# A change to a kernel

A Trainium2 kernel in raw Bass. Each change is traced through the code before it is run; then its result is given, and at the end why.

## The inputs

From the reference program:

~~~python
kernel_name = 'mk_decoder_postln_d1_seqx_r8_f287f1'
~~~

The reference program's inputs, by name, type and shape:

~~~text
x: float32 [32, 64, 128]
ctx_1024: float32 [32, 64, 128]
L0_attn_wq_sem: float32 [128, 64]
L0_attn_wk_sem: float32 [128, 64]
L0_attn_wq_geo: float32 [128, 64]
L0_attn_wk_geo: float32 [128, 64]
L0_attn_wv: float32 [128, 128]
L0_attn_wo: float32 [128, 128]
L0_attn_k_sem_null: float32 [64]
L0_attn_k_geo_null: float32 [64]
L0_attn_v_null: float32 [128]
L0_xattn_Wq: float32 [128, 128]
L0_xattn_bq: float32 [128]
L0_xattn_Wk: float32 [128, 128]
L0_xattn_bk: float32 [128]
L0_xattn_Wv: float32 [128, 128]
L0_xattn_bv: float32 [128]
L0_xattn_Wo: float32 [128, 128]
L0_xattn_bo: float32 [128]
L0_ffn_W1: float32 [8, 128, 512]
L0_ffn_b1: float32 [8, 512]
L0_ffn_W2: float32 [8, 512, 128]
L0_ffn_b2: float32 [8, 128]
L0_ffn_Wr: float32 [128, 8]
L0_ffn_br: float32 [8]
~~~

## The kernel

This version passes the check below. Parts that the changes do not touch are left out, as marked.

~~~python
from contextlib import ExitStack
import numpy as np
import concourse.bass as bass
from concourse import mybir
ALU = mybir.AluOpType
ACT = mybir.ActivationFunctionType
AX = mybir.AxisListType
F32 = mybir.dt.float32
BF16 = mybir.dt.bfloat16
I32 = mybir.dt.int32
U32 = mybir.dt.uint32
P = 128
B, T, D = 32, 64, 128
H, HD = 16, 8
E, F = 8, 512
NT = B * T // P
BPT = P // T
EPS = 1e-5
STRIPS, HPS = 4, 4
FC = F // P
SLOTS = (NT * P + E * (P - 1)) // P
PAD_ROWS = NT + 1
REGION = PAD_ROWS * P
ROW = D + 2
NO_TOKEN = 1 << 20
WROW = F + FC
SCALE = 0.5
RING = 6
PAIR = 2 * (HD + 1)
KW = T + 1
EXT = D + E
UCOLS = E + 2 * BPT * 4
CHUNK = 3
CONSTS = [("ident", 128), ("cos8", 8), ("sin4", 4), ("strip_head", 4), ("causal", T),
# ... lines 35 to 41 left out
NCONST = _at
FIRST_CONSTS, SECOND_CONSTS = COL["center"][0], COL["tap_of"][0]
def routed_at(t):
    return max(t + 2, 5 + t // 2)
class Group:
    def __init__(self, n, first, size):
        self.n, self.first, self.size = n, first, size
        self.tiles, self.span = range(first, first + size), slice(first, first + size)
        self.ready = routed_at(first + size - 1)
        self.parts = (size + 1) // 2
        self.more = self.parts - 1
        self.mixed_at = self.ready + (2 if self.ready + 1 >= NT else 3)
        self.wide_before = 0
    def part(self, k):
        return slice(self.first + 2 * k, min(self.first + 2 * k + 2, self.first + self.size))
GROUPS = [Group(0, 0, 4), Group(1, 4, 4), Group(2, 8, 2), Group(3, 10, 2), Group(4, 12, 2), Group(5, 14, 2)]
for _g in GROUPS[1:]:
    _g.wide_before = GROUPS[_g.n - 1].wide_before + (GROUPS[_g.n - 1].parts > 1)
LAST = GROUPS[-1]
STEPS = LAST.mixed_at + LAST.more + 4
def due(step, lag):
    return [g for g in GROUPS if g.ready + lag == step]
def due_mixed(step, lag):
    return [g for g in GROUPS if g.mixed_at + g.more + lag == step]
def first_mixed_in(step):
    return [g for g in GROUPS if g.mixed_at == step]
def second_mixed_in(step):
    return [g for g in GROUPS if g.more and g.mixed_at + 1 == step]
def routed_in(step):
    return [t for t in range(NT) if routed_at(t) == step]
class Tile:
# ... lines 73 to 75 left out
    def __add__(self, k):
        return Tile(self.c + k, self.i, self.U)
    def ring(self, size):
        return self.c % size
    def turn(self, size):
        return self.c // size if self.i is None else self.i * (self.U // size) + self.c // size
def run_steps(eng, step, total, U, tail):
    looped = (total - tail) // U
    with eng.Fori(0, looped) as i:
# ... lines 85 to 88 left out
def decoder_layer(nc, a, out):
    with ExitStack() as ctx:
        def sb(name, shape, dt=F32):
            return ctx.enter_context(nc.sbuf_tensor(name, shape, dt))
        def sem(name):
            return ctx.enter_context(nc.semaphore(name))
        rows_dram = nc.dram_tensor("token_rows", (E * REGION + P, ROW), F32, kind="Internal").ap()
        ps = ctx.enter_context(nc.psum_tensor("ps", [P, 8, 512], F32))
# ... lines 97 to 99 left out
        zero_col, exp_first = sb("zero_col", [P, 1]), sb("exp_first", [P, 1])
# ... lines 101 to 110 left out
        def const(name, parts=P):
            lo, hi = COL[name]
            return consts[0:parts, lo:hi]
# ... lines 114 to 123 left out
        routed = sb("routed", [P, NT, UCOLS])
# ... lines 125 to 152 left out
        gelu_first = sb("gelu_first", [P, 1])
# ... lines 154 to 158 left out
        S = {name: sem(name) for name in """
# ... lines 160 to 177 left out
        X_LOADS = [(0, 1), (1, 2), (2, 3), (3, 4), (4, 8), (8, 12), (12, 16)]
# ... lines 179 to 187 left out
            def load(self, first, n=RING):
                regs = [self.regs[(first.c + k) % RING] for k in range(n)]
                self.eng.reg_load(regs, self.table[0:1, bass.ds(first.n, n)])
# ... lines 191 to 196 left out
        strips_ps = ps[:, 0:STRIPS, 0:HPS * KW].rearrange("p s (h k) -> p s h k", k=KW)
        turned_ps = ps[:, 4, :]
        wo_ps, routed_ps = ps[:, 5, 256:384], ps[:, 5, 384:512]
        attn_ps, free6 = ps[:, 6, 0:H * (HD + 1)], ps[:, 6, 144:512]
        qkT_ps, v_ps, attnT_ps = ps[:, 7, 0:256], ps[:, 7, 256:384], ps[:, 7, 384:512]
        counts_ps = ps[:, 2, 0:E]
        def proj_ps(t):
            return ps[:, {1: 6, 2: 4}.get(t, 5), 0:256]
        def alone(step):
            return step >= NT
        def late(g):
            return alone(g.ready + 1)
        def mean_ps(g):
# ... lines 210 to 213 left out
        def ranks_ps(g):
            return ps[:, 3, 0:E * g.size] if alone(g.mixed_at + g.more + 2) else free6[:, 304:304 + E * g.size]
        def scale_routed(eng, ops, g):
            eng.wait_ge(S["rstd_ready"], g.n + 1)
            eng.wait_ge(S["routed_ready"], g.ready - routed_at(0) + 1)
            ops.tensor_tensor(x1[:, g.span, D:], routed[:, g.span, :], rstd[:, 0, g.span].unsqueeze(2).to_broadcast([P, g.size, UCOLS]),
                              ALU.mult).then_inc(S["scaled_ready"], 1)
        def taps(eng, ops, g):
            eng.wait_ge(S["m_exp"], g.n + 1)
            shape = [P, g.size, 8, 8]
            ops.tensor_tensor(w_taps[:, 0:g.size, :, :], w_tok[:, g.span, :].unsqueeze(2).to_broadcast(shape),
                              const("tap_of").rearrange("p (r c) -> p r c", c=8).unsqueeze(1).to_broadcast(shape),
                              ALU.mult).then_inc(S["taps_ready"], 1)
        def circulants(eng, ops, g):
            eng.wait_ge(S["perm_ready"], g.n + 1)
            eng.wait_ge(S["m_rec"], g.n + 1)
            ops.tensor_tensor(w_norm[:, g.span, :], w_perm[:, g.span, :],
                              w_rec[:, g.span].unsqueeze(2).to_broadcast([P, g.size, 8]), ALU.mult).then_inc(S["wnorm_ready"], 1)
            eng.wait_ge(S["wnorm_ready"], g.n + 1)
            shape = [P, g.size, 16, 8]
            ops.tensor_tensor(circ[:, g.span, :].rearrange("p t (a r) -> p t a r", r=8),
                              const("band").rearrange("p (a r) -> p a r", r=8).unsqueeze(1).to_broadcast(shape),
                              w_norm[:, g.span, :].unsqueeze(2).to_broadcast(shape), ALU.mult).then_inc(S["circ_ready"], 1)
# ... lines 237 to 305 left out
        def _(pool):
# ... lines 307 to 311 left out
            def k_blocks(t):
                pool.wait_ge(S["qkT_ready"], t + 1)
                r = t % 2
                src = qkT[:, r, P:2 * P].rearrange("p (b k) -> p b k", b=BPT).unsqueeze(2).to_broadcast([P, BPT, HPS, T])
                m = const("strip_head").unsqueeze(1).unsqueeze(3).to_broadcast([P, BPT, HPS, T])
                nc.gpsimd.tensor_tensor(k4[:, r, :, :, 0:T], src, m, ALU.mult).then_inc(S["k4_ready"], 1)
            def null_values(t):
                pool.wait_ge(S["null_e_ready"], t + 1)
                if t >= 2:
                    pool.wait_ge(S["attn_w"], t - 1)
                r = t % 2
                nc.gpsimd.tensor_tensor(null_v[:, r, :].rearrange("p (h w) -> p h w", w=HD + 1),
                                        null_e[:, r, :].unsqueeze(2).to_broadcast([P, H, HD + 1]),
                                        vnull[:, :].rearrange("p (h w) -> p h w", w=HD + 1), ALU.mult).then_inc(S["null_v_ready"], 1)
            def inverse_std(g):
                pool.wait_ge(S["eps_ready"], g.n + 1)
                nc.gpsimd.tensor_tensor(rstd[:, 0, g.span], var_eps[:, 0, g.span], const("minus_half")[:, g.span], ALU.pow).then_inc(S["rstd_ready"], 1)
            def second_inverse_std(g):
                pool.wait_ge(S["squared"], g.first + g.size)
                nc.gpsimd.tensor_scalar(var_eps[:, 1, g.span], square_sum[:, g.span], 1.0 / D, EPS, ALU.mult, ALU.add).then_inc(S["eps2_ready"], 1)
                pool.wait_ge(S["eps2_ready"], g.n + 1)
                nc.gpsimd.tensor_tensor(rstd[:, 1, g.span], var_eps[:, 1, g.span], const("minus_half")[:, g.span], ALU.pow).then_inc(S["rstd2_ready"], 1)
            def context_bias(c):
                pool.wait_ge(S["cw_taken"], c + 1)
                cw_c = cw[:, CHUNK * c:min(CHUNK * c + CHUNK, NT), :]
                nc.gpsimd.tensor_tensor(cw_c, cw_c, bvo[:, :].unsqueeze(1).to_broadcast(list(cw_c.shape)), ALU.add).then_inc(S["cw_ready"], 1)
            def scatter(g):
                pool.wait_ge(S["slots_ready"], g.n + 1)
                pool.wait_ge(S["gate_ready"], g.n + 1)
                pool.wait_ge(S["x2_ready"], g.first + g.size)
                for t in g.tiles:
                    pool.indirect_dma_start(out=rows_dram, out_offset=bass.IndirectOffsetOnAxis(ap=slots[:, t:t + 1], axis=0),
                                            in_=rows[:, t, :], in_offset=None, bounds_check=E * REGION - 1,
                                            oob_is_err=False).then_inc(S["scattered"], 16)
            nc.gpsimd.memset(pad_rows[:, :, 0:D + 1], 0.0).then_inc(S["pads_made"], 1)
            nc.gpsimd.memset(pad_rows[:, :, D + 1:D + 2].bitcast(I32), NO_TOKEN).then_inc(S["pads_made"], 1)
            rope_add(0)
            rope_add(1)
            pool.wait_ge(S["consts_in"], 16)
            k_blocks(0)
            rope_add(2)
            k_blocks(1)
            k_blocks(2)
            pool.wait_ge(S["vnull_ready"], 1)
            for t in range(STEPS):
                for g in due(t, 1):
                    inverse_std(g)
                for g in due_mixed(t, 1):
                    second_inverse_std(g)
                for g in due(t, 1):
                    if not late(g):
                        scale_routed(pool, nc.gpsimd, g)
                if t + 3 < NT:
                    rope_add(t + 3)
                if t < NT:
                    null_values(t)
                for g in due(t, 2):
                    if not late(g):
                        circulants(pool, nc.gpsimd, g)
                if due_mixed(t, 3) == GROUPS[0:1]:
                    pool.wait_ge(S["pads_in"], 16 * (E + 1))
                for g in due_mixed(t, 3):
                    scatter(g)
                if t + 3 < NT:
                    k_blocks(t + 3)
                if t == 2:
                    pool.wait_ge(S["wvo_ready"], 1)
                if 2 <= t and CHUNK * (t - 2) < NT:
                    context_bias(t - 2)
                if t == 3:
                    pool.wait_ge(S["late_consts_in"], 16)
                    pool.wait_ge(S["ids_in"], 16)
                    nc.gpsimd.tensor_copy(rows[:, :, D + 1:D + 2].bitcast(I32).squeeze(2), token_ids[:, :])
                for g in due(t, 1):
                    if not late(g):
                        taps(pool, nc.gpsimd, g)
            def deviation(t):
                r = t.ring(2)
                turn = count_first(pool, t.n + 1)
                pool.wait_ge(S["z_eps"], turn)
                nc.gpsimd.tensor_tensor(z_rstd[:, r, 1:2], z_rstd[:, r, 0:1], const("minus_half")[:, 0:1], ALU.pow).then_inc(S["z_rs"], 1)
            def store(t):
                q = t.ring(RING)
                turn = count_first(pool, t.n + 1)
                pool.wait_ge(S["z_ready"], turn)
                pool.indirect_dma_start(out=out, out_offset=bass.IndirectOffsetOnAxis(ap=z_token[:, q, :].bitcast(U32), axis=0),
                                        in_=z_out[:, q, :], in_offset=None, bounds_check=NT * P - 1,
# ... lines 399 to 405 left out
            for r in range(RING):
                pool.wait_ge(stored[r], 16 * ((SLOTS - 1 - r) // RING + 1))
        @block.tensor
        def _(pe):
            def project(t):
                pe.wait_ge(x_in[t], 16)
                if t >= 3:
                    pe.wait_ge(S["rope_b_done"], t)
                if t >= 7:
                    pe.wait_ge(S["wo_used"], t - 6)
                nc.tensor.matmul(proj_ps(t), xT[:, t, :], wqk[:, :], start=True, stop=True).then_inc(S["proj_done"], 1)
            def turn_qk(t):
                r = t % 4
                pe.wait_ge(S["rope_done"], t + 1)
                if t >= 1:
                    pe.wait_ge(S["v_ready"], t)
                if t >= 5:
                    pe.wait_ge(S["attnT_ready"], t - 4)
                nc.tensor.transpose(qkT_ps[:, 0:128], roped[:, r, 0:128], ident)
                nc.tensor.transpose(qkT_ps[:, 128:256], roped[:, r, 128:256], ident)
                for b in range(BPT):
                    for half in range(2):
                        heads = wv[:, :].rearrange("d (g two w) -> d two g w", two=2, w=HD)[:, half, :, :]
                        last = nc.tensor.matmul(v_ps[64 * half:64 * half + 64, b * T:(b + 1) * T], xT[:, t, b * T:(b + 1) * T],
                                                heads, start=True, stop=True)
                last.then_inc(S["v_done"], 1)
# ... lines 432 to 451 left out
            def turn_probs(t, half):
                r = t % 2
                pe.wait_ge(used[half], t + 1)
                if t + half >= 1:
                    pe.wait_ge(S["probsT_ready"], t * 2 + half)
                for c in range(4 * half, 4 * half + 4):
                    last = nc.tensor.transpose(turned_ps[:, (c % 4) * P:(c % 4 + 1) * P], probs[:, r, c * P:(c + 1) * P], ident)
                last.then_inc(S["probsT_done"], 1)
            def mix_values(t):
                r = t % 2
                pe.wait_ge(S["probsT_ready"], t * 2 + 2)
                pe.wait_ge(S["v_ready"], t + 1)
                for c in range(8):
                    for b in range(BPT):
                        at = PAIR * (8 * b + c)
                        last = nc.tensor.matmul(ps[b * T:(b + 1) * T, 6, PAIR * c:PAIR * (c + 1)], probsT[:, r, c, b * T:(b + 1) * T],
                                                v_blocks[:, t % 4, at:at + PAIR], start=True, stop=True)
                last.then_inc(S["attn_done"], 1)
            def turn_attn(t):
                pe.wait_ge(S["attn_ready"], t + 1)
                pe.wait_ge(S["v_ready"], min(t + 5, NT))
                if t >= 1:
                    pe.wait_ge(S["attnT_ready"], t)
                nc.tensor.transpose(attnT_ps, attn[:, t % 2, :], ident).then_inc(S["attnT_done"], 1)
            def project_out(t):
                pe.wait_ge(S["attnT_ready"], t + 1)
                if t >= 1:
                    pe.wait_ge(S["wo_used"], t)
                pe.wait_ge(S["rope_b_done"], min(t + 6, NT))
                nc.tensor.matmul(wo_ps, attnT[:, t, :], wo[:, :], start=True, stop=True).then_inc(S["wo_done"], 1)
            def weight_folds():
                pe.wait_ge(S["weights_in"], 48)
                pe.wait_ge(S["center_in"], 16)
                pe.wait_ge(S["cols_in"], 16)
                nc.tensor.matmul(free6[:, 0:128], xattn_w[:, 3, :], xattn_w[:, 2, :], start=True, stop=True)
                nc.tensor.matmul(free6[:, 128:256], xattn_w[:, 0, :], const("center"), start=True, stop=True)
                nc.tensor.matmul(free6[:, 256:257], xattn_w[:, 3, :], cols[:, 3:4], start=True, stop=True)
                nc.tensor.matmul(free6[:, 264:264 + E], const("center"), wr[:, :], start=True, stop=True).then_inc(S["folds1_done"], 1)
# ... lines 490 to 505 left out
            def query_bias():
# ... lines 507 to 511 left out
                last.then_inc(S["bias_done"], 1)
            def context(c, t):
                pe.wait_ge(S["ctxT_in"], 16)
                pe.wait_ge(S["wvo_ready"], 1)
                pe.wait_ge(S["probsT_ready"], 2 * t)
                for k, i in enumerate(range(CHUNK * c, min(CHUNK * c + CHUNK, NT))):
                    last = nc.tensor.matmul(turned_ps[:, k * EXT:(k + 1) * EXT], ctxT[:, i * P:(i + 1) * P], wvo[:, :], start=True, stop=True)
                last.then_inc(S["cw_done"], 1)
            def route(tiles):
                pe.wait_ge(S["x_route_ready"], 1)
                pe.wait_ge(S["a_route_ready"], 1)
                for k, t in enumerate(tiles):
                    out_t = routed_ps[:, k * UCOLS:(k + 1) * UCOLS]
                    nc.tensor.matmul(out_t, attnT[:, t, :], a_route[:, t, :], start=True, stop=False)
                    last = nc.tensor.matmul(out_t, xT[:, t, :], x_route[:, t, :], start=False, stop=True)
                last.then_inc(S["routed_done"], 1)
            def means(g):
                if alone(g.ready + 1):
                    pe.wait_ge(S["m_sub"], g.n)
                pe.wait_ge(S["bias_ready"], 1)
                out_g = mean_ps(g)
                nc.tensor.matmul(out_g, ident, mean_bias[:, g.span, :].rearrange("p t c -> p (t c)"), start=True, stop=False, skip_group_check=True)
                pe.wait_ge(S["scaled_ready"], g.n + 1)
                for b in range(BPT):
                    rows_b = slice(b * T, (b + 1) * T)
                    last = nc.tensor.matmul(out_g[rows_b, :], ones_f[rows_b, :], x1[rows_b, g.span, EXT + 8 * b:EXT + 8 * b + 8],
                                            start=False, stop=True, skip_group_check=True)
                last.then_inc(S["mean_done"], 1)
            def mix_context(g, k, done):
                if alone(g.mixed_at):
                    pe.wait_ge(S["y2_a_ready"], g.n)
                pe.wait_ge(S["cw_ready"], -(-(g.first + g.size) // CHUNK))
                pe.wait_ge(S["circ_ready"], g.n + 1)
                for j, t in enumerate(range(g.part(k).start, g.part(k).stop)):
                    last = nc.tensor.matmul(mix_ps(g, k)[:, j * EXT:(j + 1) * EXT], circ[:, t, :], cw[:, t, :], start=True, stop=True)
                last.then_inc(S[done], 1)
            def ranks(g):
                if alone(g.mixed_at + g.more + 2):
                    pe.wait_ge(S["ranks_taken"], g.n)
                pe.wait_ge(S["ranks_in"], 1)
                out_g = ranks_ps(g)
                last = nc.tensor.matmul(out_g, ones_b, region_b[:, 0:E * g.size], start=True, stop=False, skip_group_check=True)
                for t in range(g.first):
                    last = nc.tensor.matmul(out_g, ones_b, onehot[:, t:t + 1, :].to_broadcast([P, g.size, E]),
                                            start=False, stop=True, skip_group_check=True)
                if g is LAST:
                    for t in range(g.first):
                        nc.tensor.matmul(counts_ps, ones_b, onehot[:, t, :], start=(t == 0), stop=False)
                pe.wait_ge(S["onehot_ready"], g.n + 1)
                oh = onehot[:, g.span, :].rearrange("p t e -> p (t e)")
                last = nc.tensor.matmul(out_g, tri_b, oh, start=False, stop=True, skip_group_check=True)
                for s in range(1, g.size):
                    last = nc.tensor.matmul(out_g[:, E * s:], ones_b, oh[:, 0:E * (g.size - s)], start=False, stop=True, skip_group_check=True)
                last.then_inc(S["ranks_done"], 1)
                if g is LAST:
                    for t in g.tiles:
                        last = nc.tensor.matmul(counts_ps, ones_b, onehot[:, t, :], start=False, stop=(t == NT - 1))
                    last.then_inc(S["counts_done"], 1)
            def sixth_bank_read(t):
                made = {0: ("folds1_ready", 4), 1: ("folds2_ready", 2), 2: ("sk_ready", 1), 3: ("x_route_ready", 1), 4: ("a_route_ready", 1),
                        5: ("bias_ready", 1)}
                if t in made:
                    name, count = made[t]
                    pe.wait_ge(S[name], count)
                if 1 <= t < NT + 1:
                    pe.wait_ge(S["attn_ready"], t)
                for g in due(t, 1):
                    pe.wait_ge(S["m_sub"], g.n + 1)
                for g in first_mixed_in(t):
                    pe.wait_ge(S["y2_a_ready"], g.n + 1)
                for g in second_mixed_in(t):
                    pe.wait_ge(S["y2_b_ready"], g.wide_before + 1)
                for g in due_mixed(t, 2):
                    pe.wait_ge(S["ranks_taken"], g.n + 1)
# ... lines 586 to 592 left out
            pe.wait_ge(S["mask_ready"], 1)
            pe.wait_ge(S["knull_ready"], 1)
            scores(0)
            turn_qk(1)
            project(3)
            turn_qk(2)
            for t in range(STEPS):
                if 2 <= t < NT + 2:
                    turn_attn(t - 2)
                if 2 <= t and CHUNK * (t - 2) < NT:
                    context(t - 2, t)
                if t + 1 < NT:
                    scores(t + 1)
                if t == 0:
                    pe.wait_ge(S["rope_b_done"], 3)
                if t <= NT:
                    sixth_bank_read(t - 1)
                if 1 <= t < NT + 1:
                    mix_values(t - 1)
                if t == 0:
                    weight_folds()
                if t == 1:
                    centered_folds()
                if t == 2:
# ... lines 617 to 629 left out
                for g in due(t, 1):
                    means(g)
                if t == 2:
                    pe.wait_ge(S["wo_in"], 16)
                if routed_in(t - 1):
                    pe.wait_ge(S["routed_ready"], t - routed_at(0))
                if 2 <= t < NT + 2:
                    project_out(t - 2)
                if routed_in(t):
                    route(routed_in(t))
                if t + 4 < NT:
                    project(t + 4)
                if t < NT:
                    if 2 <= t and CHUNK * (t - 2) < NT:
                        pe.wait_ge(S["cw_taken"], t - 1)
                    turn_probs(t, 0)
                if t + 3 < NT:
                    turn_qk(t + 3)
                if t < NT:
                    turn_probs(t, 1)
            def gxT_ps(r):
                return ps[:, 4 + r, 0:P]
            def y_ps(r):
                return ps[:, 6 + r, 0:D]
            def hT_ps(r, c):
                return ps[:, 2 * r + c // 2, (c % 2) * P:(c % 2 + 1) * P]
# ... lines 656 to 707 left out
        def _(act):
# ... lines 709 to 712 left out
            def take_probsT(t, half):
                act.wait_ge(S["probsT_done"], t * 2 + 1 + half)
                nc.scalar.activation(probsT[:, t % 2, 4 * half:4 * half + 4, :].rearrange("p a b -> p (a b)"), turned_ps,
                                     ACT.Exp, scale=SCALE).then_inc(S["probsT_ready"], 1)
            def take_attnT(t):
                act.wait_ge(S["attnT_done"], t + 1)
                copy(attnT[:, t, :], attnT_ps).then_inc(S["attnT_ready"], 1)
            def take_qv(t):
                act.wait_ge(S["v_done"], t + 1)
                copy(qkT[:, t % 2, :], qkT_ps).then_inc(S["qkT_ready"], 1)
                for half in range(2):
                    rows_h = slice(64 * half, 64 * half + 64)
                    dst = v_blocks[rows_h, t % 4, :].rearrange("p (g w) -> p g w", w=PAIR)
                    src = v_ps[rows_h, :].rearrange("p (g w) -> p g w", w=HD)
                    last = copy(dst[:, :, half * (HD + 1):half * (HD + 1) + HD], src)
                last.then_inc(S["v_ready"], 1)
            def null_weights(t):
                act.wait_ge(used[1], t + 1)
                if t >= 2:
                    act.wait_ge(S["null_v_ready"], t - 1)
                nc.scalar.activation(null_e[:, t % 2, :], probs[:, t % 2, H * T:H * T + H], ACT.Exp, scale=SCALE).then_inc(S["null_e_ready"], 1)
            def take_context(c):
                act.wait_ge(S["cw_done"], c + 1)
                tiles = slice(CHUNK * c, min(CHUNK * c + CHUNK, NT))
                n = EXT * (tiles.stop - tiles.start)
                copy(cw[:, tiles, :].rearrange("p a b -> p (a b)"), turned_ps[:, 0:n]).then_inc(S["cw_taken"], 1)
            def first_norm(g):
                act.wait_ge(S["shift_ready"], g.n + 1)
                for t in g.tiles:
                    nc.scalar.activation(x1[:, t, 0:D], y_all[:, t, :], ACT.Identity, scale=rstd[:, 0, t:t + 1],
                                         bias=shift[:, t:t + 1]).then_inc(S["x1_ready"], 1)
            def square_sums(g, k, ready, count):
                act.wait_ge(S[ready], count)
                for t in range(g.part(k).start, g.part(k).stop):
                    nc.scalar.activation(rows[:, t, 0:D], y2[:, t, 0:D], ACT.Square, accum_out=square_sum[:, t:t + 1]).then_inc(S["squared"], 1)
            def second_norm(g):
                act.wait_ge(S["rstd2_ready"], g.n + 1)
                for t in g.tiles:
                    nc.scalar.activation(rows[:, t, 0:D], y2[:, t, 0:D], ACT.Identity, scale=rstd[:, 1, t:t + 1]).then_inc(S["x2_ready"], 1)
            def exp_means(g):
                act.wait_ge(S["m_sub"], g.n + 1)
                nc.scalar.activation(w_tok[:, g.span, :], w_tok[:, g.span, :], ACT.Exp).then_inc(S["m_exp"], 1)
            def exp_logits(g):
                act.wait_ge(S["ld_ready"], g.n + 1)
                nc.scalar.activation(lex[:, g.span, :], lg[:, g.span, :], ACT.Exp).then_inc(S["lex_ready"], 1)
            act.wait_ge(S["blocks_zero"], 1)
            take_qv(0)
            take_qv(1)
            null_weights(0)
            take_qv(2)
            for t in range(STEPS):
                if 2 <= t < NT + 2:
                    take_attnT(t - 2)
                for g in due_mixed(t, 2):
                    exp_logits(g)
                    if g is LAST:
                        nc.scalar.activation(gelu_first[:, :], zero_col[:, :], ACT.Gelu)
                for g in due(t, 2):
                    first_norm(g)
                for g in due_mixed(t, 1):
                    second_norm(g)
                if 2 <= t and CHUNK * (t - 2) < NT:
                    take_context(t - 2)
                if t < NT:
                    take_probsT(t, 0)
                if t + 3 < NT:
                    take_qv(t + 3)
                if t < NT:
                    take_probsT(t, 1)
                if t + 1 < NT:
                    null_weights(t + 1)
                for g in due(t, 1):
                    exp_means(g)
                for g in first_mixed_in(t):
                    square_sums(g, 0, "y2_a_ready", g.n + 1)
                for g in second_mixed_in(t):
                    square_sums(g, 1, "y2_b_ready", g.wide_before + 1)
            act.wait_ge(S["e_ready"], 1)
            slot_experts = SlotValues(act, "first_w1_of", e_i, E - 1)
            slot_experts.load(Tile(0))
            def load_w1(t):
                act.dma_start(w1[:, t.c, :], a["w1"][bass.ds(slot_experts.of(t) * P, P), :]).then_inc(w1_in[t.c], 16)
            for n in range(RING):
                load_w1(Tile(n))
            def take_rows(t):
                act.wait_ge(S["gxT_done"], t.n + 1)
                copy(gxT[:, t.ring(2), :], ps[:, 4 + t.ring(2), 0:P]).then_inc(S["gxT_ready"], 1)
            def gelu(t):
                r, q = t.ring(2), t.ring(RING)
# ... lines 802 to 819 left out
        def _(dve):
            v = nc.vector
            route_step = [0]
            def chained(ins, name="route"):
                route_step[0] += 1
                ins.then_inc(S["route"], 1)
                dve.wait_ge(S["route"], route_step[0])
# ... lines 827 to 852 left out
            def normalize(t):
                r = t % 2
                heads = attn_ps.rearrange("p (h w) -> p h w", w=HD + 1)
                dve.wait_ge(S["attn_done"], t + 1)
                dve.wait_ge(S["null_v_ready"], t + 1)
                v.tensor_tensor(attn_ps, attn_ps, null_v[:, r, :], ALU.add).then_inc(S["attn_w"], 1)
                dve.wait_ge(S["attn_w"], t + 1)
                v.reciprocal(rden[:, r, :], heads[:, :, HD]).then_inc(S["attn_r"], 1)
                dve.wait_ge(S["attn_r"], t + 1)
                v.tensor_tensor(attn[:, r, :].rearrange("p (h w) -> p h w", w=HD), heads[:, :, 0:HD],
                                rden[:, r, :].unsqueeze(2).to_broadcast([P, H, HD]), ALU.mult).then_inc(S["attn_ready"], 1)
            def residual(t):
                dve.wait_ge(S["wo_done"], t + 1)
                dve.wait_ge(S["proj_done"], min(t + 7, NT))
                v.tensor_tensor(y_all[:, t, :], wo_ps, x_all[:, t, :], ALU.add).then_inc(S["wo_used"], 1)
                dve.wait_ge(S["wo_used"], t + 1)
                v.bn_stats(stats[:, t, :], y_all[:, t, :]).then_inc(S["stats_ready"], 1)
# ... lines 870 to 891 left out
            def weight_folds():
                dve.wait_ge(S["folds1_done"], 1)
                dve.wait_ge(S["cols_in"], 16)
                v.tensor_copy(wvoT[:, :], free6[:, 0:128]).then_inc(S["folds1_ready"], 1)
                v.tensor_copy(wqc[:, :], free6[:, 128:256]).then_inc(S["folds1_ready"], 1)
                v.tensor_tensor(bvo_col[:, :], free6[:, 256:257], cols[:, 4:5], ALU.add).then_inc(S["folds1_ready"], 1)
                v.tensor_copy(const("wr_room"), free6[:, 264:264 + E]).then_inc(S["folds1_ready"], 1)
# ... lines 899 to 905 left out
            def context_sums(c):
                span = slice(c * B // 4, (c + 1) * B // 4)
                dve.wait_ge(S["ctxT_in"], 16)
                v.tensor_reduce(sumT[:, span], ctxT[:, :].rearrange("p (b k) -> p b k", k=T)[:, span, :], AX.X, ALU.add).then_inc(S["ctx_sums"], 1)
# ... lines 910 to 922 left out
                v.tensor_copy(a_route[:, :, E:], free6[:, 0:256].rearrange("p (t c) -> p t c", c=16)).then_inc(S["a_route_ready"], 1)
            def query_bias():
                dve.wait_ge(S["bias_done"], 1)
                v.tensor_copy(mean_bias[:, :, :], free6[:, 0:128].rearrange("p (t c) -> p t c", c=8)).then_inc(S["bias_ready"], 1)
            def take_routed(t):
                tiles = routed_in(t)
                v.tensor_copy(routed[:, tiles[0]:tiles[-1] + 1, :], routed_ps[:, 0:UCOLS * len(tiles)].rearrange("p (t c) -> p t c", c=UCOLS)).then_inc(S["routed_ready"], 1)
            def variance(g):
                dve.wait_ge(S["stats_ready"], g.first + g.size)
                for t in g.tiles:
                    v.bn_aggr(mv[:, t, :], stats[:, t, :]).then_inc(S["agg_ready"], 1)
                dve.wait_ge(S["agg_ready"], g.first + g.size)
                v.tensor_scalar(var_eps[:, 0, g.span], mv[:, g.span, 1], EPS, None, ALU.add).then_inc(S["eps_ready"], 1)
            def shifts(g):
                dve.wait_ge(S["rstd_ready"], g.n + 1)
                v.scalar_tensor_tensor(shift[:, g.span], mv[:, g.span, 0], -1.0, rstd[:, 0, g.span], ALU.mult, ALU.mult).then_inc(S["shift_ready"], 1)
            def subtract_mean_max(g):
                dve.wait_ge(S["mean_done"], g.n + 1)
                mean = mean_ps(g).rearrange("p (t c) -> p t c", c=8)
                v.tensor_reduce(w_max[:, g.span], mean, AX.X, ALU.max).then_inc(S["m_max"], 1)
                dve.wait_ge(S["m_max"], g.n + 1)
                v.tensor_tensor(w_tok[:, g.span, :], mean, w_max[:, g.span].unsqueeze(2).to_broadcast([P, g.size, 8]),
                                ALU.subtract).then_inc(S["m_sub"], 1)
            def weight_sums(g):
                dve.wait_ge(S["m_exp"], g.n + 1)
                v.tensor_reduce(w_sum[:, g.span], w_tok[:, g.span, :], AX.X, ALU.add).then_inc(S["m_sum"], 1)
                dve.wait_ge(S["m_sum"], g.n + 1)
                v.reciprocal(w_rec[:, g.span], w_sum[:, g.span]).then_inc(S["m_rec"], 1)
            def permute(g):
                dve.wait_ge(S["taps_ready"], g.n + 1)
                v.tensor_reduce(w_perm[:, g.span, :], w_taps[:, 0:g.size, :, :], AX.X, ALU.add).then_inc(S["perm_ready"], 1)
            def second_sum(g, k, done, count, ready):
                dve.wait_ge(S[done], count)
                dve.wait_ge(S["x1_ready"], g.first + g.size)
                dve.wait_ge(S["scaled_ready"], g.n + 1)
                tiles = g.part(k)
                v.tensor_tensor(y2[:, tiles, :], mix_ps(g, k).rearrange("p (t d) -> p t d", d=EXT), x1[:, tiles, 0:EXT],
                                ALU.add).then_inc(S[ready], 1)
            def choose(g):
                shape = [P, g.size, E]
                lg_g, eqr_g, top = lg[:, g.span, :], eqr[:, g.span, :], lmax[:, g.span]
                dve.wait_ge(S["rstd2_ready"], g.n + 1)
                for t in g.tiles:
                    v.scalar_tensor_tensor(lg[:, t, :], y2[:, t, D:EXT], rstd[:, 1, t:t + 1], br_bc[:, :], ALU.mult, ALU.add).then_inc(S["lg_ready"], 1)
                dve.wait_ge(S["lg_ready"], g.first + g.size)
                v.tensor_reduce(top, lg_g, AX.X, ALU.max).then_inc(S["lmax_ready"], 1)
                dve.wait_ge(S["lmax_ready"], g.n + 1)
                for t in g.tiles:
                    v.scalar_tensor_tensor(eqr[:, t, :], lg[:, t, :], lmax[:, t:t + 1], const("rev8"), ALU.is_equal, ALU.mult).then_inc(S["eqr_ready"], 1)
                dve.wait_ge(S["eqr_ready"], g.first + g.size)
                v.tensor_reduce(first[:, g.span], eqr_g, AX.X, ALU.max).then_inc(S["first_ready"], 1)
                dve.wait_ge(S["first_ready"], g.n + 1)
                v.tensor_tensor(onehot[:, g.span, :], eqr_g, first[:, g.span].unsqueeze(2).to_broadcast(shape), ALU.is_equal).then_inc(S["onehot_ready"], 1)
                v.tensor_tensor(lg_g, lg_g, top.unsqueeze(2).to_broadcast(shape), ALU.subtract).then_inc(S["ld_ready"], 1)
            def gates(g):
                dve.wait_ge(S["lex_ready"], g.n + 1)
                v.tensor_reduce(lsum[:, g.span], lex[:, g.span, :], AX.X, ALU.add).then_inc(S["lsum_ready"], 1)
                dve.wait_ge(S["lsum_ready"], g.n + 1)
                v.reciprocal(rows[:, g.span, D:D + 1].squeeze(2), lsum[:, g.span]).then_inc(S["gate_ready"], 1)
            def place(g):
                dve.wait_ge(S["ranks_done"], g.n + 1)
                v.tensor_tensor(slot_f[:, g.span, :], ranks_ps(g).rearrange("p (t e) -> p t e", e=E), onehot[:, g.span, :], ALU.mult).then_inc(S["ranks_taken"], 1)
                dve.wait_ge(S["ranks_taken"], g.n + 1)
                v.tensor_reduce(slots[:, g.span], slot_f[:, g.span, :], AX.X, ALU.max).then_inc(S["slots_ready"], 1)
            def sixth_bank_written(t):
                made = ["folds1_done", "folds2_done", "sk_done", "x_route_done", "a_route_done", "bias_done"]
                if t < len(made):
                    dve.wait_ge(S[made[t]], 1)
                if 1 <= t < NT + 1:
                    dve.wait_ge(S["attn_done"], t)
                for g in due_mixed(t, 2):
                    dve.wait_ge(S["ranks_done"], g.n + 1)
                for g in second_mixed_in(t):
                    dve.wait_ge(S["mix_b_done"], g.wide_before + 1)
                for g in first_mixed_in(t):
                    dve.wait_ge(S["mix_a_done"], g.n + 1)
                for g in due(t, 1):
                    dve.wait_ge(S["mean_done"], g.n + 1)
            for t in range(STEPS):
                for g in due(t, 2):
                    if not late(g):
                        weight_sums(g)
                        permute(g)
                for g in due(t, 1):
                    if late(g):
                        scale_routed(dve, v, g)
                if t + 3 < NT:
                    rope(t + 3)
                if t == 2:
                    dve.wait_ge(S["late_consts_in"], 16)
                    v.tensor_copy(tri_b, const("earlier"))
                    v.memset(ones_f[:, :], 1.0)
                    v.memset(ones_b, 1.0)
                    v.tensor_copy(region_b.rearrange("p (t e) -> p t e", e=E), const("region_part").unsqueeze(1).to_broadcast([P, 4, E])).then_inc(S["ranks_in"], 1)
                if t + 1 < NT:
                    subtract_max(t + 1)
                if not alone(t):
                    sixth_bank_written(t)
                if 1 <= t < NT + 1:
                    normalize(t - 1)
                if t == 0:
                    weight_folds()
                if t == 1:
                    centered_folds()
                if t == 2:
# ... lines 1028 to 1040 left out
                for g in due_mixed(t, 2):
                    place(g)
                if t == 2:
                    dve.wait_ge(S["x_all_in"], 16)
                if routed_in(t):
                    dve.wait_ge(S["routed_done"], t - routed_at(0) + 1)
                if 2 <= t < NT + 2:
                    residual(t - 2)
                if routed_in(t):
                    take_routed(t)
                for g in due(t, 0):
                    variance(g)
                for g in due(t, 1):
                    shifts(g)
                for g in due_mixed(t, 2):
                    gates(g)
                if t == 5:
                    dve.wait_ge(S["router_in"], 16)
                for g in due_mixed(t, 1):
                    choose(g)
                for g in due(t, 1):
                    if late(g):
                        weight_sums(g)
                        taps(dve, v, g)
                        permute(g)
                        circulants(dve, v, g)
                if t < 2:
                    context_sums(2 * t)
                    context_sums(2 * t + 1)
            dve.wait_ge(S["counts_done"], 1)
            chained(v.tensor_copy(cnt[:, :], counts_ps))
            chained(v.tensor_tensor(over[:, :, :], cnt[:, :].unsqueeze(2).to_broadcast([P, E, 16]),
                                    const("thresholds").unsqueeze(1).to_broadcast([P, E, 16]), ALU.is_gt))
            chained(v.tensor_reduce(ntile[:, :], over[:, :, :], AX.X, ALU.add))
            v.tensor_scalar(jump[:, :], ntile[:, :], float(-P), float(REGION), ALU.mult, ALU.add)
            chained(v.tensor_tensor(tmp64[:, :, :], const("upto8").rearrange("p (a b) -> p a b", b=E),
# ... lines 1077 to 1162 left out
def kernel(**inputs):
# ... lines 1164 to 1167 left out
    L = "L0_attn_"
# ... lines 1169 to 1171 left out
    A = "L0_xattn_"
    M = "L0_ffn_"
# ... lines 1174 to 1188 left out
    aps = {k: nc.dram_tensor("in_" + k, v.shape, mybir.dt.from_np(v.dtype), kind="ExternalInput").ap() for k, v in arrays.items()}
    out = nc.dram_tensor("out_0", (B * T, D), F32, kind="ExternalOutput").ap()
# ... lines 1191 to 1194 left out
~~~

## The check

Each version is built for the chip and then run in the instruction-level simulator with its race detector on. The run must end, and the outputs must be finite and agree with the reference within bounds. A version can fail by a data race, a semaphore race, a deadlock, NaN or inf, wrong values, a read of memory that it has not written, or a refusal by the build. The simulator fills memory that was never written with NaN and refuses most reads of bytes that still belong to an earlier tile.

## Change 1, to the kernel above

~~~diff
--- before.py
+++ after.py
@@ -58,7 +58,8 @@
 for _g in GROUPS[1:]:
     _g.wide_before = GROUPS[_g.n - 1].wide_before + (GROUPS[_g.n - 1].parts > 1)
 LAST = GROUPS[-1]
-STEPS = LAST.mixed_at + LAST.more + 4
+BEHIND = GROUPS[1:]
+CONTEXT_AT = {2: 0, 3: 1, 4: 2, 12: 3, 13: 4, 14: 5}
 def due(step, lag):
     return [g for g in GROUPS if g.ready + lag == step]
 def due_mixed(step, lag):
@@ -200,6 +201,9 @@
         attn_ps, free6 = ps[:, 6, 0:H * (HD + 1)], ps[:, 6, 144:512]
         qkT_ps, v_ps, attnT_ps = ps[:, 7, 0:256], ps[:, 7, 256:384], ps[:, 7, 384:512]
         counts_ps = ps[:, 2, 0:E]
+        def routed_of(t):
+            at = UCOLS * (t - NT)
+            return ps[:, 2, 256 + at:256 + at + UCOLS] if alone(t) else routed_ps
         def proj_ps(t):
             return ps[:, {1: 6, 2: 4}.get(t, 5), 0:256]
         def alone(step):
@@ -353,21 +357,18 @@
             k_blocks(1)
             k_blocks(2)
             pool.wait_ge(S["vnull_ready"], 1)
-            for t in range(STEPS):
+            for t in range(NT):
                 for g in due(t, 1):
                     inverse_std(g)
                 for g in due_mixed(t, 1):
                     second_inverse_std(g)
                 for g in due(t, 1):
-                    if not late(g):
-                        scale_routed(pool, nc.gpsimd, g)
+                    scale_routed(pool, nc.gpsimd, g)
                 if t + 3 < NT:
                     rope_add(t + 3)
-                if t < NT:
-                    null_values(t)
+                null_values(t)
                 for g in due(t, 2):
-                    if not late(g):
-                        circulants(pool, nc.gpsimd, g)
+                    circulants(pool, nc.gpsimd, g)
                 if due_mixed(t, 3) == GROUPS[0:1]:
                     pool.wait_ge(S["pads_in"], 16 * (E + 1))
                 for g in due_mixed(t, 3):
@@ -376,15 +377,25 @@
                     k_blocks(t + 3)
                 if t == 2:
                     pool.wait_ge(S["wvo_ready"], 1)
-                if 2 <= t and CHUNK * (t - 2) < NT:
-                    context_bias(t - 2)
+                if t in CONTEXT_AT:
+                    context_bias(CONTEXT_AT[t])
                 if t == 3:
                     pool.wait_ge(S["late_consts_in"], 16)
                     pool.wait_ge(S["ids_in"], 16)
                     nc.gpsimd.tensor_copy(rows[:, :, D + 1:D + 2].bitcast(I32).squeeze(2), token_ids[:, :])
                 for g in due(t, 1):
-                    if not late(g):
-                        taps(pool, nc.gpsimd, g)
+                    taps(pool, nc.gpsimd, g)
+            g1, g2, g3, g4, g5 = BEHIND
+            inverse_std(g4)
+            scatter(g1)
+            second_inverse_std(g3)
+            inverse_std(g5)
+            scatter(g2)
+            second_inverse_std(g4)
+            scatter(g3)
+            second_inverse_std(g5)
+            scatter(g4)
+            scatter(g5)
             def deviation(t):
                 r = t.ring(2)
                 turn = count_first(pool, t.n + 1)
@@ -517,11 +528,11 @@
                 for k, i in enumerate(range(CHUNK * c, min(CHUNK * c + CHUNK, NT))):
                     last = nc.tensor.matmul(turned_ps[:, k * EXT:(k + 1) * EXT], ctxT[:, i * P:(i + 1) * P], wvo[:, :], start=True, stop=True)
                 last.then_inc(S["cw_done"], 1)
-            def route(tiles):
+            def route(step):
                 pe.wait_ge(S["x_route_ready"], 1)
                 pe.wait_ge(S["a_route_ready"], 1)
-                for k, t in enumerate(tiles):
-                    out_t = routed_ps[:, k * UCOLS:(k + 1) * UCOLS]
+                for k, t in enumerate(routed_in(step)):
+                    out_t = routed_of(step)[:, k * UCOLS:(k + 1) * UCOLS]
                     nc.tensor.matmul(out_t, attnT[:, t, :], a_route[:, t, :], start=True, stop=False)
                     last = nc.tensor.matmul(out_t, xT[:, t, :], x_route[:, t, :], start=False, stop=True)
                 last.then_inc(S["routed_done"], 1)
@@ -596,18 +607,17 @@
             turn_qk(1)
             project(3)
             turn_qk(2)
-            for t in range(STEPS):
-                if 2 <= t < NT + 2:
+            for t in range(NT):
+                if t >= 2:
                     turn_attn(t - 2)
-                if 2 <= t and CHUNK * (t - 2) < NT:
-                    context(t - 2, t)
+                if t in CONTEXT_AT:
+                    context(CONTEXT_AT[t], t)
                 if t + 1 < NT:
                     scores(t + 1)
                 if t == 0:
                     pe.wait_ge(S["rope_b_done"], 3)
-                if t <= NT:
-                    sixth_bank_read(t - 1)
-                if 1 <= t < NT + 1:
+                sixth_bank_read(t - 1)
+                if t >= 1:
                     mix_values(t - 1)
                 if t == 0:
                     weight_folds()
@@ -633,20 +643,42 @@
                     pe.wait_ge(S["wo_in"], 16)
                 if routed_in(t - 1):
                     pe.wait_ge(S["routed_ready"], t - routed_at(0))
-                if 2 <= t < NT + 2:
+                if t in CONTEXT_AT and t + 3 >= NT:
+                    pe.wait_ge(S["cw_taken"], CONTEXT_AT[t] + 1)
+                if t + 3 >= NT:
+                    turn_probs(t, 0)
+                if t >= 2:
                     project_out(t - 2)
                 if routed_in(t):
-                    route(routed_in(t))
+                    route(t)
                 if t + 4 < NT:
                     project(t + 4)
-                if t < NT:
-                    if 2 <= t and CHUNK * (t - 2) < NT:
-                        pe.wait_ge(S["cw_taken"], t - 1)
+                if t + 3 < NT:
+                    if t in CONTEXT_AT:
+                        pe.wait_ge(S["cw_taken"], CONTEXT_AT[t] + 1)
                     turn_probs(t, 0)
-                if t + 3 < NT:
                     turn_qk(t + 3)
-                if t < NT:
-                    turn_probs(t, 1)
+                if t == NT - 1:
+                    turn_attn(t - 1)
+                turn_probs(t, 1)
+            g1, g2, g3, g4, g5 = BEHIND
+            mix_context(g3, 0, "mix_a_done")
+            sixth_bank_read(NT - 1)
+            mix_values(NT - 1)
+            pe.wait_ge(S["routed_ready"], NT - routed_at(0))
+            project_out(NT - 2)
+            route(NT)
+            means(g4)
+            turn_attn(NT - 1)
+            ranks(g2)
+            project_out(NT - 1)
+            route(NT + 1)
+            means(g5)
+            mix_context(g4, 0, "mix_a_done")
+            ranks(g3)
+            mix_context(g5, 0, "mix_a_done")
+            ranks(g4)
+            ranks(g5)
             def gxT_ps(r):
                 return ps[:, 4 + r, 0:P]
             def y_ps(r):
@@ -760,25 +792,21 @@
             take_qv(1)
             null_weights(0)
             take_qv(2)
-            for t in range(STEPS):
-                if 2 <= t < NT + 2:
+            for t in range(NT):
+                if t >= 2:
                     take_attnT(t - 2)
                 for g in due_mixed(t, 2):
                     exp_logits(g)
-                    if g is LAST:
-                        nc.scalar.activation(gelu_first[:, :], zero_col[:, :], ACT.Gelu)
                 for g in due(t, 2):
                     first_norm(g)
                 for g in due_mixed(t, 1):
                     second_norm(g)
-                if 2 <= t and CHUNK * (t - 2) < NT:
-                    take_context(t - 2)
-                if t < NT:
-                    take_probsT(t, 0)
+                if t in CONTEXT_AT:
+                    take_context(CONTEXT_AT[t])
+                take_probsT(t, 0)
                 if t + 3 < NT:
                     take_qv(t + 3)
-                if t < NT:
-                    take_probsT(t, 1)
+                take_probsT(t, 1)
                 if t + 1 < NT:
                     null_weights(t + 1)
                 for g in due(t, 1):
@@ -787,6 +815,24 @@
                     square_sums(g, 0, "y2_a_ready", g.n + 1)
                 for g in second_mixed_in(t):
                     square_sums(g, 1, "y2_b_ready", g.wide_before + 1)
+            g1, g2, g3, g4, g5 = BEHIND
+            take_attnT(NT - 2)
+            exp_logits(g2)
+            square_sums(g3, 0, "y2_a_ready", g3.n + 1)
+            exp_means(g4)
+            take_attnT(NT - 1)
+            first_norm(g4)
+            second_norm(g3)
+            exp_logits(g3)
+            exp_means(g5)
+            square_sums(g4, 0, "y2_a_ready", g4.n + 1)
+            first_norm(g5)
+            second_norm(g4)
+            exp_logits(g4)
+            square_sums(g5, 0, "y2_a_ready", g5.n + 1)
+            second_norm(g5)
+            exp_logits(g5)
+            nc.scalar.activation(gelu_first[:, :], zero_col[:, :], ACT.Gelu)
             act.wait_ge(S["e_ready"], 1)
             slot_experts = SlotValues(act, "first_w1_of", e_i, E - 1)
             slot_experts.load(Tile(0))
@@ -926,7 +972,7 @@
                 v.tensor_copy(mean_bias[:, :, :], free6[:, 0:128].rearrange("p (t c) -> p t c", c=8)).then_inc(S["bias_ready"], 1)
             def take_routed(t):
                 tiles = routed_in(t)
-                v.tensor_copy(routed[:, tiles[0]:tiles[-1] + 1, :], routed_ps[:, 0:UCOLS * len(tiles)].rearrange("p (t c) -> p t c", c=UCOLS)).then_inc(S["routed_ready"], 1)
+                v.tensor_copy(routed[:, tiles[0]:tiles[-1] + 1, :], routed_of(t)[:, 0:UCOLS * len(tiles)].rearrange("p (t c) -> p t c", c=UCOLS)).then_inc(S["routed_ready"], 1)
             def variance(g):
                 dve.wait_ge(S["stats_ready"], g.first + g.size)
                 for t in g.tiles:
@@ -984,6 +1030,11 @@
                 v.tensor_tensor(slot_f[:, g.span, :], ranks_ps(g).rearrange("p (t e) -> p t e", e=E), onehot[:, g.span, :], ALU.mult).then_inc(S["ranks_taken"], 1)
                 dve.wait_ge(S["ranks_taken"], g.n + 1)
                 v.tensor_reduce(slots[:, g.span], slot_f[:, g.span, :], AX.X, ALU.max).then_inc(S["slots_ready"], 1)
+            def late_weights(g):
+                weight_sums(g)
+                taps(dve, v, g)
+                permute(g)
+                circulants(dve, v, g)
             def sixth_bank_written(t):
                 made = ["folds1_done", "folds2_done", "sk_done", "x_route_done", "a_route_done", "bias_done"]
                 if t < len(made):
@@ -998,14 +1049,10 @@
                     dve.wait_ge(S["mix_a_done"], g.n + 1)
                 for g in due(t, 1):
                     dve.wait_ge(S["mean_done"], g.n + 1)
-            for t in range(STEPS):
+            for t in range(NT):
                 for g in due(t, 2):
-                    if not late(g):
-                        weight_sums(g)
-                        permute(g)
-                for g in due(t, 1):
-                    if late(g):
-                        scale_routed(dve, v, g)
+                    weight_sums(g)
+                    permute(g)
                 if t + 3 < NT:
                     rope(t + 3)
                 if t == 2:
@@ -1016,9 +1063,8 @@
                     v.tensor_copy(region_b.rearrange("p (t e) -> p t e", e=E), const("region_part").unsqueeze(1).to_broadcast([P, 4, E])).then_inc(S["ranks_in"], 1)
                 if t + 1 < NT:
                     subtract_max(t + 1)
-                if not alone(t):
-                    sixth_bank_written(t)
-                if 1 <= t < NT + 1:
+                sixth_bank_written(t)
+                if t >= 1:
                     normalize(t - 1)
                 if t == 0:
                     weight_folds()
@@ -1044,7 +1090,7 @@
                     dve.wait_ge(S["x_all_in"], 16)
                 if routed_in(t):
                     dve.wait_ge(S["routed_done"], t - routed_at(0) + 1)
-                if 2 <= t < NT + 2:
+                if t >= 2:
                     residual(t - 2)
                 if routed_in(t):
                     take_routed(t)
@@ -1058,15 +1104,40 @@
                     dve.wait_ge(S["router_in"], 16)
                 for g in due_mixed(t, 1):
                     choose(g)
-                for g in due(t, 1):
-                    if late(g):
-                        weight_sums(g)
-                        taps(dve, v, g)
-                        permute(g)
-                        circulants(dve, v, g)
                 if t < 2:
                     context_sums(2 * t)
                     context_sums(2 * t + 1)
+            g1, g2, g3, g4, g5 = BEHIND
+            scale_routed(dve, v, g4)
+            second_sum(g3, 0, "mix_a_done", g3.n + 1, "y2_a_ready")
+            normalize(NT - 1)
+            residual(NT - 2)
+            dve.wait_ge(S["routed_done"], NT - routed_at(0) + 1)
+            take_routed(NT)
+            subtract_mean_max(g4)
+            shifts(g4)
+            place(g2)
+            gates(g2)
+            residual(NT - 1)
+            dve.wait_ge(S["routed_done"], NT + 1 - routed_at(0) + 1)
+            take_routed(NT + 1)
+            variance(g5)
+            late_weights(g4)
+            scale_routed(dve, v, g5)
+            choose(g3)
+            subtract_mean_max(g5)
+            shifts(g5)
+            second_sum(g4, 0, "mix_a_done", g4.n + 1, "y2_a_ready")
+            late_weights(g5)
+            place(g3)
+            gates(g3)
+            choose(g4)
+            second_sum(g5, 0, "mix_a_done", g5.n + 1, "y2_a_ready")
+            place(g4)
+            gates(g4)
+            choose(g5)
+            place(g5)
+            gates(g5)
             dve.wait_ge(S["counts_done"], 1)
             chained(v.tensor_copy(cnt[:, :], counts_ps))
             chained(v.tensor_tensor(over[:, :, :], cnt[:, :].unsqueeze(2).to_broadcast([P, E, 16]),
~~~

### Trace

1. The diff in order.
- `BEHIND`, `CONTEXT_AT` replace `STEPS`.
- `routed_of(t)`: from step 16 on, bank 2, columns 256 + 24*(t-16) upward (UCOLS = 8+16 = 24); otherwise `routed_ps` in bank 5.
- Pool: loop cut to 16 steps; context chunks 3 to 5 move to steps 12 to 14; a written tail follows.
- PE: `route(step)`; the first `turn_probs` half comes earlier for t >= 13; `turn_attn(14)` moves into step 15; a written tail.
- Act: the same cut, a tail, and Gelu preload last.
- DVE: `take_routed` uses `routed_of`; `late_weights`; a tail.

2. Schedule numbers. `routed_at`: 5,5,6,6,7,7,8, then t+2, so 17 for tile 15. Group ready: 6, 9, 11, 13, 15, 17. `mixed_at`: 9, 12, 14, 16, 17, 19. Inside the 16 steps fall means of g0 to g3, first mixing of g0 to g2, second norms of g0 to g2, ranks steps of g0 and g1, scatter of g0. `late` holds only for g4 and g5, whose lag 1 is 16 and 18, so the dropped `late` tests never mattered below step 16.

3. Is any call lost? Pool tail: `inverse_std` g4, g5; second g3 to g5; scatter g1 to g5. PE: mix g3 to g5, means g4, g5, ranks g2 to g5, project_out 14, 15, route 16, 17, mix_values 15, turn_attn 15. Act: exp_logits g2 to g5, squares g3 to g5, second_norm g3 to g5, first_norm and exp_means g4, g5. DVE: place and gates g2 to g5, choose g3 to g5, second_sum g3 to g5. Every counter reaches its old total in group order.

4. Is a late context chunk in time? Needed `cw_ready`: g0 2, g1 3, g2 ceil(10/3)=4, g3 4, g4 5, g5 6. g2 mixes at step 14; chunk 3 is biased at 12. Bank 4: `context` waits `probsT_ready >= 2*t`, so both halves of t-1 are taken; `turn_probs(t, 0)` waits `cw_taken >= CONTEXT_AT[t] + 1`: 4, 5, 6 at 12, 13, 14. Act issues `take_context` before `take_probsT`. At step 14 Act first needs `second_norm(g1)`, from Pool step 14, which needs `eps_ready` 4 from DVE step 13 and `squared` 8 from Act step 13. No edge leads to PE's later work. The allocation lines for `ctxT` and `wvo` are left out, so aliasing there cannot be examined.

5. Earlier `turn_probs(t, 0)` at 13 to 15: it still follows `mix_values(t-1)`, so Act's overwrite of `probsT[t % 2]` after `probsT_done` remains behind the readers of t-2. `turn_attn(14)` waits `attn_ready` 15 (DVE `normalize(14)`, whose `attn_done` 15 PE issued earlier), `v_ready` 16 and `attnT_ready` 14; bank 7 is then free of Act reads. The second half of `turn_probs(15)` follows it without a cycle.

6. Bank 2 for `route(16)`. Scores occupy columns 0:260 of banks 0 to 3, overlapping 256:260. The last scores were made at step 14; `turn_probs(15, ...)` waits `used[0]` and `used[1]` at 16. `subtract_max` is partly left out; those counters are what mark `probs` made from the scores, so DVE is past them. The `mean_ps` and `mix_ps` bodies are left out, so their late banks are not visible.

7. Can `route(17)` write bank 2 while DVE runs `take_routed(16)` there? Disjoint columns still collide, per the Trainium skill's PSUM page, within one bank and quadrant. The old loop waited `routed_ready` 12 here; the tail waits only `NT - routed_at(0)` = 11. `scaled_ready` 5 does not help: `scale_routed(g4)` needs only 15-5+1 = 11 and precedes `take_routed(16)`. `wo_used` 15 comes from `residual(14)`, also before it.

8. `project_out(15)` also waits `attnT_ready` 16. Act's tail issues `exp_means(g4)` before `take_attnT(NT - 1)`, and `exp_means` waits `m_sub` 5, made by `subtract_mean_max(g4)`, which DVE issues after `take_routed(16)`. The PSUM page of the Trainium skill gives VectorE and ScalarE strict FIFO queues, and the VectorE page drains each op before the next starts. So `m_sub` 5 follows the read, and `route(17)` is ordered through Act.

9. Bank 2 for counts: `means(g5)` waits `scaled_ready` 6, whose `scale_routed(g5)` waits `routed_ready` 17-5+1 = 13, the second late copy. `ranks(g5)` comes afterwards, so counts do not meet that read. `start=True` clearing bits there hits only finished groups.

10. Banks 5 and 6. `routed_ready` 11 precedes `project_out(14)`; `wo_used` 15 precedes `project_out(15)`. `sixth_bank_read(15)` waits `attn_ready` 15 and `ranks_taken` 2; g2's `y2_a_ready` was waited at step 15. `normalize(15)` waits `attn_done` 16, and PE writes bank 6 no more in this tail. `ranks_ps(g2)` is bank 3 since 14+0+2 = 16. ranks g3, g4, g5 wait `ranks_taken` 3, 4, 5; mixing waits `y2_a_ready` 3, 4, 5; means g5 waits `m_sub` 5.

11. Tail deadlock, run by hand. DVE scale g4 (`rstd_ready` 5 from Pool's first call); PE mix g3; second_sum g3; PE mix_values 15, project_out 14 after Act's attnT 14, route 16, means g4; DVE normalize, residual 14, copy, `m_sub` 5; Act exp g4, attnT 15 (turn_attn 15 is already issued); PE ranks g2 (`onehot_ready` 3 from step 15), project_out 15, route 17; DVE place and gates g2, residual 15, copy, variance g5, late_weights g4. Pool second std g3 needs `squared` 12, available; then std g5 gives scale g5. choose g3 gets `rstd2_ready` 4; means g5; PE mix g4 gives second_sum g4; Act reaches exp_means g5 after `ld_ready` 4; late_weights g5; ranks g3 gives place g3; choose g4 gets `squared` 14; mix g5, second_sum g5; ranks g4, place g4; choose g5; ranks g5; place and gates g5. Everything drains.

12. Shared increments across engines: DVE's fifth `scaled_ready` follows `rstd_ready` 5, issued after Pool's fourth. Its fifth `taps_ready` follows `permute(g3)`. Its fifth `circ_ready` and `wnorm_ready` follow `mix_a_done` 4, for which PE waited `circ_ready` 4. No wait can be met by the wrong increment. `w_taps` reuse for g4 and g5 stays behind `permute` on DVE, with the wait of `weight_sums` on `m_sum` 5 and 6 between.

13. Operands: `routed_of` slices are fp32, at most 48 columns in bank 5 and 24 in bank 2; DVE copies one PSUM input. Legal. DVE, not Pool, reads the PSUM.

14. Forecast: a pass. The riskiest access is `route(17)` into bank 2 beside `take_routed(16)`, closed by `exp_means(g4)` standing before `take_attnT(NT - 1)` together with `pe.wait_ge(S["attnT_ready"], t + 1)`. The remaining doubt is the unprinted late banks of `mean_ps` and `mix_ps` and buffer aliasing.

Verdict before the run: it passes the check (chance of passing: 82 in 100).

### Result

The version passed the check.

## Why change 1 passed

A near version failed with a data race:

~~~text
PsumBankConflict: PSUM bank conflict (core 0): PE WRITE(ps) and the earlier Activation READ(ps) both use PSUM bank 4, partitions 0-31, and nothing orders them: the earlier instruction is Activation instruction #130 and engine PE is only synchronized with Activation instructions through #122.
Prior Instruction I-2974 : ACT Activation wait:S[cw_done]>=5 out=[dt.float32@cw_set+1632:[[2176, 128], [1, 408]]] in=[dt.float32@ps_set+2048:[[4096, 128], [1, 408]], 0, 1, 0] func=ActivationFunctionType.Copy  update:S[cw_taken]++1
[cut]
~~~

From that version to this one:

~~~diff
--- before.py
+++ after.py
@@ -644,4 +644,6 @@
                 if routed_in(t - 1):
                     pe.wait_ge(S["routed_ready"], t - routed_at(0))
+                if t in CONTEXT_AT and t + 3 >= NT:
+                    pe.wait_ge(S["cw_taken"], CONTEXT_AT[t] + 1)
                 if t + 3 >= NT:
                     turn_probs(t, 0)
~~~

The tightest place is PSUM bank 4 (`turned_ps`). `context` writes a context chunk there, ACT's `take_context` copies it out, and `turn_probs(t, 0)` then overwrites it. From t = 13 the change calls `turn_probs(t, 0)` ahead of `project_out`, away from the old `cw_taken` wait. At step 13 its own waits are `used[0]` >= 14 and `probsT_ready` >= 26. On ACT both halves of step 12 come before `take_context(4)`, so 26 does not cover that copy.

This version has `pe.wait_ge(S["cw_taken"], CONTEXT_AT[t] + 1)` under `t + 3 >= NT`, giving 5 at step 13 and 6 at step 14. At step 12 the later branch waits for 4.

The near version lacks only those two lines. Its message names ACT's read: `cw_done>=5`, 408 = 3 * 136 columns, `cw` offset 1632 = 12 * 136 (chunk 4), `ps` offset 2048 = 4 * 512 (bank 4). PE was synchronized only through #122, the read being #130. The PE write is likely the first transpose of `turn_probs(13, 0)`; the message prints no id for it.

The rule comes from the message and from the Trainium skill's PSUM page: two engines on one bank and quadrant need ordering. In the starting kernel `pe.wait_ge(S["cw_taken"], t - 1)` stood directly before `turn_probs(t, 0)`.

The trace in hindsight. The forecast was right. Step 4 decided it: it names bank 4, the `cw_taken` wait and its values 4, 5, 6, which recount correctly.

Step 8 is false in "drains each op before the next starts": the VectorE page adds that a next op which is not held starts earlier, and that DRAIN is no data-visibility fence. The strict FIFO and the `m_sub` chain remain; the simulator accepted the order, and the chip is not run.

Step 10's "PE writes bank 6 no more in this tail" rests on the left-out `mean_ps` and `mix_ps`, as do the late banks in steps 6 and 9. The pass settles those doubts and the aliasing doubt for the simulator. Step 14 ranked `route(17)` above the bank 4 overwrite.

To carry over. When a PE write into a shared PSUM bank is moved earlier, check that the wait for the other engine's last read of that bank moved with it, on every step where the bank has a second user. A wait on that engine's earlier work does not cover a read queued after it.
